# A change to a kernel

A Trainium2 kernel in raw Bass. Each change is traced through the code before it is run; then its result is given, and at the end why.

## The inputs

From the reference program:

~~~python
kernel_name = 'mk_dlrm_tower_d1_rec_r8_851d7a'
~~~

The reference program's inputs, by name, type and shape:

~~~text
dense_ctx: float32 [2048, 16]
ids: int32 [2048, 40]
tbl_0: float32 [1000, 64]
tbl_1: float32 [12500, 64]
tbl_2: float32 [1250, 64]
tbl_3: float32 [1250, 64]
tbl_4: float32 [125000, 64]
tbl_5: float32 [12500, 64]
tbl_6: float32 [12500, 64]
tbl_7: float32 [1000, 64]
tbl_8: float32 [125000, 64]
tbl_9: float32 [12500, 64]
tbl_10: float32 [1000, 64]
tbl_11: float32 [1000, 64]
tbl_12: float32 [1000, 64]
tbl_13: float32 [125000, 64]
tbl_14: float32 [1000, 64]
tbl_15: float32 [1250, 64]
tbl_16: float32 [1250, 64]
tbl_17: float32 [12500, 64]
tbl_18: float32 [1000, 64]
tbl_19: float32 [1250, 64]
tbl_20: float32 [1000, 64]
tbl_21: float32 [1000, 64]
tbl_22: float32 [1250, 64]
tbl_23: float32 [12500, 64]
tbl_24: float32 [1250, 64]
tbl_25: float32 [12500, 64]
tbl_26: float32 [12500, 64]
tbl_27: float32 [1000, 64]
tbl_28: float32 [1250, 64]
tbl_29: float32 [1000, 64]
tbl_30: float32 [1000, 64]
tbl_31: float32 [1000, 64]
tbl_32: float32 [1000, 64]
tbl_33: float32 [1000, 64]
tbl_34: float32 [1000, 64]
tbl_35: float32 [1000, 64]
tbl_36: float32 [1000, 64]
tbl_37: float32 [1000, 64]
tbl_38: float32 [1000, 64]
tbl_39: float32 [1000, 64]
W_top1: float32 [796, 512]
b_top1: float32 [512]
W_top2: float32 [512, 256]
b_top2: float32 [256]
W_top3: float32 [256, 1]
L0_rec_param: float32 [64, 780, 64]
~~~

## The kernel

This version passes the check below.

~~~python
from contextlib import ExitStack
from itertools import product
import concourse.bass as bass
import numpy as np
from concourse import mybir
F32 = mybir.dt.float32
I32 = mybir.dt.int32
ALU = mybir.AluOpType
ACT = mybir.ActivationFunctionType
AX = mybir.AxisListType
P = 128
FIELDS = 40
E = 64
B = 2048
CH = 512
NCH = B // CH
BT = CH // P
DENSE = 16
H1, H2 = 512, 256
DUOS = FIELDS // 2
FIELD_AT = list(range(34, 40)) + list(range(34))
HOT = [0, 1, 2]
VOCAB = 1000
PIECES = 8
PIECE = VOCAB // PIECES
MOST = PIECE // 16 * 16
ROWS = 8
ROW_DUOS = [[0, 1, 2, 3], [4, 5, 6, 7]]
KEPT = ROW_DUOS[0] + ROW_DUOS[1]
HALVES = len(ROW_DUOS)
SIDE = ROWS // 2
SECOND = 14
BATCH = 4
SAMPLES = [(_m, 0) for _m in range(SIDE, DUOS)] + [(_m, 1) for _m in range(SECOND, DUOS)]
SAMPLES.sort()
FIELD_UNITS = []
for _m in range(DUOS):
    _done = [d for x, h in SAMPLES if x == _m for d in ROW_DUOS[h]]
    FIELD_UNITS += [("full", _m, _k) for _k in range(_m) if _k not in _done]
    if _m % 2:
        FIELD_UNITS.append(("diag", _m - 1, _m))
NF = len(FIELD_UNITS) // BATCH
NS = len(SAMPLES)
DVE_SUMS = [1, 4, 7, 9, 12, 15, 18, 20]
ACT_SUMS = [i for i in range(NS) if i not in DVE_SUMS]
EARLY = 2
LATE = 18
BATCHES = []
_made = 0
for _j in range(NF):
    BATCHES.append(("fields", _j))
    while _made < NS and (_made < EARLY if _j == 1 else _made * (NF - 2) < NS * _j - LATE):
        BATCHES.append(("samples", _made))
        _made += 1
NB = len(BATCHES)
NU = BATCH * NB
AT = {x: n for n, x in enumerate(BATCHES)}
assert NU == 200 and NF * BATCH == len(FIELD_UNITS)
QUADS = BATCH // 2
SLOTS = 16
GROUP_BATCHES = SLOTS // QUADS
FGROUPS = -(-NF // GROUP_BATCHES)
SGROUPS = -(-NS * 2 * ROWS // P)
PER_GROUP = P // (2 * ROWS)
GROUPS = [("fields", 0), ("samples", 0), ("fields", 1), ("samples", 1), ("fields", 2), ("samples", 2), ("fields", 3)]
NG = len(GROUPS)
GROUP_NO = {x: n for n, x in enumerate(GROUPS)}
assert NG == FGROUPS + SGROUPS
DENSE_ROW = 2 * (NF * QUADS - (FGROUPS - 1) * SLOTS)
assert DENSE_ROW + DENSE <= 32
SUM_PLACES = 2
RING = 3
PROD = 6
DPROD = 5
APROD = 6
SLACK = 1
LAYER_BATCHES = (9, 14, 19, 24, 29, 35, 41)
RAW = 4
STAGE = 4
ZS = 9
TURN = 10
LEAD = 12
FIRST_LEAD = 4
FIRST = {}
LAST = {}
for _b, (_kind, _x) in enumerate(BATCHES):
    for _i in range(BATCH):
        _u = BATCH * _b + _i
        if _kind == "fields":
            _used = FIELD_UNITS[BATCH * _x + _i][1:]
            for _d in _used:
                LAST[_d] = _u
        else:
            _used = SAMPLES[_x][:1]
            LAST[_used[0]] = _u
        for _d in range(max(_used) + 1):
            FIRST.setdefault(_d, _u)
SUM_AT = {}
for _c in range(NCH):
    for _b, (_kind, _x) in enumerate(BATCHES):
        if _kind == "fields" and (_c, _x) != (NCH - 1, NF - 1):
            _next = BATCHES[(_b + 1) % NB][0]
            SUM_AT[NU * _c + BATCH * _b + (6 if _next == "samples" else 5)] = (_c, _x)
def apart(at):
    return not any(at - 4 <= x <= at for x in SUM_AT)
AUX_AT = {}
DUO_AT = {}
_at = -TURN
_early = min(FIRST[_d] - TURN * _d for _d in range(DUOS))
for _c in range(NCH):
    for _d in range(DUOS):
        _at = max(_at + TURN - 1, NU * _c + TURN * _d + _early - (LEAD if _c else FIRST_LEAD))
        _at = max(0, min(_at, NU * _c + FIRST[_d]))
        DUO_AT[_c, _d] = _at
        if _at < NU * _c + FIRST[_d] - 4:
            DUO_AT[_c, _d] = next((_at + u for u in (0, 1, -1, 2, -2, 3) if apart(_at + u)), _at)
        AUX_AT.setdefault(DUO_AT[_c, _d], []).append(("duo", _c, _d))
def clear(at):
    return not any(at - 5 < x < at + 4 for x in AUX_AT)
def place(at, use):
    AUX_AT.setdefault(next((u for u in range(at, at + 12) if clear(u)), at), []).append(use)
BACK_AT = (3, 5, 6)
for _at, _d in zip(BACK_AT, HOT):
    AUX_AT.setdefault(_at, []).append(("back", 0, _d))
LAYERS = [("h1", 0), ("h1", 1), ("h1", 2), ("h1", 3), ("h2", 0), ("h2", 1), ("y", 0)]
for _c in range(NCH - 1):
    for _b, (_x, _n) in zip(LAYER_BATCHES, LAYERS):
        place(NU * (_c + 1) + BATCH * _b, (_x, _c, _n))
REDUCE_AT = {}
ROOM = {"h1": 5, "h2": 3}
_waiting = []
for _n in range(NCH * NU):
    _c, _u = divmod(_n, NU)
    _kind, _x = BATCHES[_u // BATCH]
    if _kind == "samples" and _x in DVE_SUMS:
        _waiting.append((_c, _x, _u % BATCH))
    _room = (_n in SUM_AT) + sum(ROOM.get(x[0], 0) for x in AUX_AT.get(_n + 1, ()))
    if _n == NCH * NU - 1 or len(_waiting) == DPROD:
        _room = max(_room, len(_waiting) if _n == NCH * NU - 1 else 1)
    for _ in range(min(_room, len(_waiting))):
        REDUCE_AT.setdefault(_n, []).append(_waiting.pop(0))
ACT_AT = {}
_at = 0
for _c in range(NCH):
    for _i in ACT_SUMS:
        for _t in range(BATCH):
            _at = max(_at + 3, 4 * (NB * _c + AT["samples", _i] + 1) + 2 * _t + SLACK)
            ACT_AT.setdefault(_at // 4, []).append((_c, _i, _t))
_last = {}
for _n, _sums in ACT_AT.items():
    for _c, _i, _t in _sums:
        _last[_c, _i // PER_GROUP] = max(_last.get((_c, _i // PER_GROUP), 0), BATCH * _n + 6)
for _n, _sums in REDUCE_AT.items():
    for _c, _i, _t in _sums:
        _last[_c, _i // PER_GROUP] = max(_last.get((_c, _i // PER_GROUP), 0), _n + 4)
for _c, _g in sorted(_last):
    if (_c, _g) != (NCH - 1, SGROUPS - 1):
        place(_last[_c, _g], ("turn", _c, _g))
AUX = [x for at in sorted(AUX_AT) for x in AUX_AT[at]]
AUX_NO = {x: n for n, x in enumerate(AUX)}
PLACE = {}
FREED = {}
_until = []
for _c in range(NCH):
    for _d in range(0, DUOS, 2):
        _free = [n for n, last in enumerate(_until) if last + RING + 1 < DUO_AT[_c, _d]]
        _n = _free[0] if _free else len(_until)
        FREED[_c, _d] = _until[_n] if _free else None
        _until[_n : _n + 1] = [NU * _c + max(LAST[_d], LAST[_d + 1])]
        PLACE[_c, _d], PLACE[_c, _d + 1] = 2 * _n, 2 * _n + 1
PLACES = 2 * len(_until)
GATHERS = [(_c, _d) for _c in range(NCH) for _d in range(DUOS) if _c or _d not in HOT]
STAGED = [x for x in GATHERS if x[1] not in KEPT]
def pair_index(r, c):
    return r * (2 * FIELDS - 1 - r) // 2 + c - r - 1
def fm_mlp_kernel(nc, dense_t, ids_t, hot_ids, tables, param_b, W1g, b1t, W2t, b2t, W3t, out):
    out_v = out.rearrange("(a n) o -> a (n o)", n=CH)
    with ExitStack() as ctx:
        def sb(name, shape, dt=F32):
            return ctx.enter_context(nc.sbuf_tensor(name, shape, dt))
        def sem(name):
            return ctx.enter_context(nc.semaphore(name))
        ident = sb("ident", [P, P])
        sel = sb("sel", [P, 62])
        idx = sb("idx", [P, NCH, FIELDS, BT], I32)
        kept = sb("kept", [P, 2, HALVES, BT, SIDE * P])
        stage = sb("stage", [P, STAGE, BT, P])
        emb = sb("emb", [P, PLACES, CH])
        raw = sb("raw", [P, RAW, BATCH * P])
        prod = sb("prod", [P, PROD, 2, CH])
        act_prod = sb("act_prod", [P, APROD, 2, CH])
        dve_prod = sb("dve_prod", [P, DPROD, 2, CH])
        sums = sb("sums", [P, BT, SUM_PLACES * P])
        z = sb("z", [P, ZS, CH])
        W1 = sb("W1", [P, NG, H1])
        W2 = sb("W2", [P, H1 // P, H2])
        W3 = sb("W3", [P, H2 // P])
        b1 = sb("b1", [P, H1 // P])
        b2 = sb("b2", [P, H2 // P])
        h1 = sb("h1", [P, H1 // P, CH])
        h2 = sb("h2", [P, H2 // P, CH])
        y_out = h1[0:1, 0, :]
        codes = sb("codes", [P, PIECES])
        ring = ctx.enter_context(nc.psum_tensor("ring", [P, RING, 2, CH], F32))
        z_ps = ctx.enter_context(nc.psum_tensor("z_ps", [P, CH], F32))
        aux = ctx.enter_context(nc.psum_tensor("aux", [P, CH], F32))
        first_idx_loaded = sem("first_idx_loaded")
        idx_loaded = sem("idx_loaded")
        ids_loaded = sem("ids_loaded")
        ids_cast = sem("ids_cast")
        rows_made = sem("rows_made")
        ids_spread = sem("ids_spread")
        hot_loaded = [sem(f"hot_loaded{i}") for i in range(len(HOT))]
        codes_made = sem("codes_made")
        hot_made = sem("hot_made")
        hot_used = sem("hot_used")
        consts_loaded = sem("consts_loaded")
        consts_made = sem("consts_made")
        ident_zero = sem("ident_zero")
        sel_zero = sem("sel_zero")
        sums_zero = sem("sums_zero")
        pool_waited = sem("pool_waited")
        kept_gathered = [[sem(f"kept_gathered{i}_{j}") for j in range(len(KEPT))] for i in range(2)]
        stage_gathered = [sem(f"stage_gathered{i}") for i in range(STAGE)]
        raw_loaded = [sem(f"raw_loaded{i}") for i in range(RAW)]
        unit_ready = sem("unit_ready")
        prod_done = sem("prod_done")
        act_reduced = sem("act_reduced")
        dve_reduced = sem("dve_reduced")
        group_summed = sem("group_summed")
        z_saved = sem("z_saved")
        dense_loaded = sem("dense_loaded")
        aux_ready = sem("aux_ready")
        aux_saved = sem("aux_saved")
        tail_ready = sem("tail_ready")
        tail_saved = sem("tail_saved")
        stored = sem("stored")
        def staged(c, d):
            if d in KEPT:
                half, at = divmod(KEPT.index(d), SIDE)
                return kept[:, c % 2, half, :, P * at : P * at + P], kept_gathered[c % 2][KEPT.index(d)], (
                    c // 2 - (d in HOT and c % 2 == 0)
                )
            n = STAGED.index((c, d))
            return stage[:, n % STAGE, :, :], stage_gathered[n % STAGE], n // STAGE
        def hot_table(j, side):
            at = j * 2 * CH + side * PIECES * E
            return act_prod.rearrange("p a b n -> p (a b n)")[0:PIECE, at : at + PIECES * E]
        hot_ids_i = h1.bitcast(I32)[0 : 2 * len(HOT), 2, :]
        hot_ids_f = h1[0 : 2 * len(HOT), 3, :]
        hot_rows = h1[0 : 2 * len(HOT), 0:2, :].rearrange("p a n -> p (a n)").rearrange("p (j n) -> p j n", n=P)
        def spread_id(j, side):
            return ring[:, j, side, :]
        def one_hot(side, k):
            return (kept[0:PIECE, 1, k // BT, k % BT, :], z[0:PIECE, k, :])[side]
        def z_place(c, kind, g):
            return (NG * c + GROUP_NO[kind, g]) % ZS
        def z_tenant(c, kind, g):
            return (NG * c + GROUP_NO[kind, g] - ZS) // NG
        def sampled(c, i, t):
            by = DVE_SUMS if i in DVE_SUMS else ACT_SUMS
            return BT * (len(by) * c + by.index(i)) + t
        def group_end(c, by, g):
            return BT * (len(by) * c + sum(1 for i in by if i < PER_GROUP * (g + 1)))
        def sums_place(c, g):
            return P * ((SGROUPS * c + g) % SUM_PLACES)
        def sums_of(c, i):
            at = sums_place(c, i // PER_GROUP) + 2 * ROWS * (i % PER_GROUP)
            return slice(at, at + 2 * ROWS)
        def sums_tenant(c, i):
            return divmod(SGROUPS * c + i // PER_GROUP - SUM_PLACES, SGROUPS)
        def h1_bank(m):
            return ring[:, (NCH * NU - RING + m // 2) % RING, m % 2, :]
        def h2_bank(m):
            return ring[:, (NCH * NU - 1) % RING, m, :]
        block = ctx.enter_context(nc.Block())
        @block.sync
        def _(sp):
            def load_weights(n):
                if n >= RAW:
                    sp.wait_ge(unit_ready, BATCH * (n - RAW + 1))
                sp.dma_start(raw[:, n % RAW, :], param_b[n % NB]).then_inc(raw_loaded[n % RAW], 16)
            def load_dense(c):
                sp.wait_ge(z_saved, FGROUPS * (c + 1))
                sp.dma_start(
                    z[DENSE_ROW : DENSE_ROW + DENSE, z_place(c, "fields", FGROUPS - 1), :],
                    dense_t[:, CH * c : CH * c + CH],
                ).then_inc(dense_loaded, 16)
            sp.dma_start(idx[:, 0, :, :], ids_t[:, 0, :, :]).then_inc(first_idx_loaded, 16)
            sp.dma_start(hot_ids_i, hot_ids).then_inc(ids_loaded, 16)
            for j, d in enumerate(HOT):
                for side in range(2):
                    whole = tables[2 * d + side].rearrange("(p k) e -> p (k e)", k=PIECES)
                    for at, to in ((0, MOST), (MOST, PIECE)):
                        sp.dma_start(hot_table(j, side)[at:to], whole[at:to]).then_inc(hot_loaded[j], 16)
            for n in range(RAW):
                load_weights(n)
            sp.dma_start(idx[:, 1:, :, :], ids_t[:, 1:, :, :]).then_inc(idx_loaded, 16)
            for n in range(RAW, 3 * RAW):
                load_weights(n)
            sp.dma_start(b1[:], b1t).then_inc(consts_loaded, 16)
            sp.dma_start(b2[:], b2t).then_inc(consts_loaded, 16)
            sp.dma_start(W3[:], W3t).then_inc(consts_loaded, 16)
            sp.dma_start(W1[:], W1g).then_inc(consts_loaded, 16)
            sp.dma_start(W2[:], W2t).then_inc(consts_loaded, 16)
            for n in range(3 * RAW, NCH * NB):
                load_weights(n)
                if n >= NB and n % NB == RAW + 1:
                    load_dense(n // NB - 1)
            load_dense(NCH - 1)
        @block.gpsimd
        def _(pool):
            pool.memset(ident[:], 0.0).then_inc(ident_zero, 1)
            pool.wait_ge(ident_zero, 1)
            pool.affine_select(
                out=ident[:], in_=ident[:], compare_op=ALU.not_equal, fill=1.0, base=0, pattern=[[-1, P]],
                channel_multiplier=1,
            ).then_inc(consts_made, 1)
            pool.iota(
                codes[:], pattern=[[1, PIECES]], base=0, channel_multiplier=PIECES, allow_small_or_imprecise_dtypes=True
            ).then_inc(codes_made, 1)
            pool.wait_ge(first_idx_loaded, 16)
            pool.sem_inc(pool_waited, 1)
            for n, (c, d) in enumerate(GATHERS):
                to, landed, times = staged(c, d)
                if n == DUOS - len(HOT):
                    pool.wait_ge(idx_loaded, 16)
                    pool.wait_ge(aux_ready, AUX_NO["duo", 0, HOT[-1]] + 1)
                if d in KEPT:
                    if c >= 2:
                        pool.wait_ge(prod_done, NU * (c - 2) + BATCH * (AT["samples", NS - 1] + 1))
                elif STAGED.index((c, d)) >= STAGE:
                    tenant = STAGED[STAGED.index((c, d)) - STAGE]
                    pool.wait_ge(aux_ready, AUX_NO["duo", tenant[0], tenant[1]] + 1)
                for i, (f, t) in enumerate(product((2 * d, 2 * d + 1), range(BT))):
                    if n and i == 0:
                        _, landed_last, times_last = staged(*GATHERS[n - 1])
                        pool.wait_ge(landed_last, 16 * 2 * BT * (times_last + 1))
                        pool.sem_inc(pool_waited, 1)
                    pool.indirect_dma_start(
                        to[:, t, E * (f % 2) : E * (f % 2) + E], None, tables[f],
                        bass.IndirectOffsetOnAxis(ap=idx[:, c, f, t : t + 1], axis=0),
                    ).then_inc(landed, 16)
        @block.scalar
        def _(act):
            def save_aux(kind, c, n):
                act.wait_ge(aux_ready, AUX_NO[kind, c, n] + 1)
                if kind == "duo":
                    if n % 2 == 0 and FREED[c, n] is not None:
                        act.wait_ge(prod_done, FREED[c, n] + 1)
                    act.activation(emb[:, PLACE[c, n], :], aux[:], ACT.Copy).then_inc(aux_saved, 1)
                elif kind == "back":
                    act.activation(staged(c, n)[0], aux.rearrange("p (t n) -> p t n", n=P), ACT.Copy).then_inc(aux_saved, 1)
                elif kind == "turn":
                    if z_tenant(c, "samples", n) >= 0:
                        act.wait_ge(aux_ready, AUX_NO["h1", z_tenant(c, "samples", n), H1 // P - 1] + 1)
                    act.activation(z[:, z_place(c, "samples", n), :], aux[:], ACT.Copy).then_inc(aux_saved, 1)
                elif kind == "h1":
                    if (c, n) == (0, 0):
                        act.wait_ge(consts_loaded, 16 * 5)
                    elif n == 0:
                        act.wait_ge(stored, 16 * c)
                    act.activation(h1[:, n, :], aux[:], ACT.Relu, bias=b1[:, n : n + 1]).then_inc(aux_saved, 1)
                elif kind == "h2":
                    act.activation(h2[:, n, :], aux[:], ACT.Relu, bias=b2[:, n : n + 1]).then_inc(aux_saved, 1)
                else:
                    act.activation(y_out, aux[0:1, :], ACT.Copy).then_inc(aux_saved, 1)
                    act.wait_ge(aux_saved, AUX_NO[kind, c, n] + 1)
                    act.dma_start(out_v[c : c + 1, :], y_out).then_inc(stored, 16)
            def save_z(c, g):
                act.wait_ge(group_summed, FGROUPS * c + g + 1)
                if z_tenant(c, "fields", g) >= 0:
                    act.wait_ge(aux_ready, AUX_NO["h1", z_tenant(c, "fields", g), H1 // P - 1] + 1)
                act.activation(z[:, z_place(c, "fields", g), :], z_ps[:], ACT.Copy).then_inc(z_saved, 1)
            def reduce(c, i, t):
                tenant = sums_tenant(c, i)
                if tenant[0] < 0:
                    act.wait_ge(sums_zero, 1)
                else:
                    act.wait_ge(aux_ready, AUX_NO["turn", tenant[0], tenant[1]] + 1)
                act.wait_ge(prod_done, NU * c + BATCH * AT["samples", i] + t + 1)
                for j in range(2 * ROWS):
                    at = E * (j % ROWS)
                    part = act_prod[:, sampled(c, i, t) % APROD, j // ROWS, at : at + E]
                    at = sums_of(c, i).start + j
                    op = act.activation(part, part, ACT.Copy, accum_out=sums[:, t, at : at + 1])
                op.then_inc(act_reduced, 1)
            for n in range(NCH * NB):
                for x in ACT_AT.get(n, ()):
                    reduce(*x)
                for u in range(BATCH * n, BATCH * n + BATCH):
                    for kind, c, i in AUX_AT.get(u, ()):
                        save_aux(kind, c, i)
                    if u in SUM_AT:
                        c, j = SUM_AT[u]
                        if j % GROUP_BATCHES == GROUP_BATCHES - 1 or j == NF - 1:
                            save_z(c, j // GROUP_BATCHES)
            last = NCH - 1
            for n in range(NCH * NB, max(ACT_AT) + 1):
                for x in ACT_AT.get(n, ()):
                    reduce(*x)
            save_z(last, FGROUPS - 1)
            act.wait_ge(tail_ready, 1)
            act.wait_ge(stored, 16 * last)
            act.activation(z[:, z_place(last, "samples", SGROUPS - 1), :], aux[:], ACT.Copy).then_inc(tail_saved, 1)
            for m in range(H1 // P):
                act.wait_ge(tail_ready, 1 + m + 1)
                act.activation(h1[:, m, :], h1_bank(m), ACT.Relu, bias=b1[:, m : m + 1]).then_inc(
                    tail_saved, 1
                )
            for m in range(H2 // P):
                act.wait_ge(tail_ready, 1 + H1 // P + m + 1)
                act.activation(h2[:, m, :], h2_bank(m), ACT.Relu, bias=b2[:, m : m + 1]).then_inc(tail_saved, 1)
            act.wait_ge(tail_ready, 1 + H1 // P + H2 // P + 1)
            act.activation(y_out, aux[0:1, :], ACT.Copy).then_inc(tail_saved, 1)
            act.wait_ge(tail_saved, 1 + H1 // P + H2 // P + 1)
            act.dma_start(out_v[last : last + 1, :], y_out).then_inc(stored, 16)
            act.wait_ge(stored, 16 * NCH)
        @block.vector
        def _(dve):
            def reduce(c, i, t):
                tenant = sums_tenant(c, i)
                if tenant[0] < 0:
                    dve.wait_ge(sums_zero, 1)
                else:
                    dve.wait_ge(aux_ready, AUX_NO["turn", tenant[0], tenant[1]] + 1)
                dve.wait_ge(prod_done, NU * c + BATCH * AT["samples", i] + t + 1)
                made = dve_prod[:, sampled(c, i, t) % DPROD, :, :].rearrange("p a (j e) -> p (a j) e", e=E)
                dve.tensor_reduce(sums[:, t, sums_of(c, i)], made, AX.X, ALU.add).then_inc(dve_reduced, 1)
            dve.wait_ge(consts_made, 1)
            dve.tensor_copy(
                hot_rows, ident[0 : 2 * len(HOT), 0:8].unsqueeze(2).to_broadcast([2 * len(HOT), 8, P])
            ).then_inc(rows_made, 1)
            dve.wait_ge(ids_loaded, 16)
            dve.tensor_copy(hot_ids_f, hot_ids_i).then_inc(ids_cast, 1)
            dve.memset(sel[:], 0.0).then_inc(sel_zero, 1)
            dve.wait_ge(sel_zero, 1)
            dve.memset(sel[0:E, 30:31], 1.0).then_inc(consts_made, 1)
            dve.memset(sel[E:P, 31:32], 1.0).then_inc(consts_made, 1)
            dve.wait_ge(codes_made, 1)
            for j in range(len(HOT)):
                for k, side in product(range(PIECES), range(2)):
                    i = 2 * k + side
                    if j and i == 2 * PIECES - 1:
                        dve.wait_ge(aux_ready, AUX_NO["duo", 0, HOT[j - 1]] + 1)
                    elif j:
                        dve.wait_ge(hot_used, (2 * PIECES - 1) * (j - 1) + i + 1)
                    if k == 0:
                        dve.wait_ge(ids_spread, 2 * j + side + 1)
                    dve.tensor_scalar(
                        one_hot(side, k), spread_id(j, side)[0:PIECE], codes[0:PIECE, k : k + 1], None, ALU.is_equal
                    ).then_inc(hot_made, 1)
            dve.memset(sums[:], 0.0).then_inc(sums_zero, 1)
            for n in range(NCH * NU):
                c, u = divmod(n, NU)
                kind, x = BATCHES[u // BATCH]
                t = u % BATCH
                dve.wait_ge(unit_ready, n + 1)
                if kind == "fields":
                    shape, m, k = FIELD_UNITS[BATCH * x + t]
                    if shape == "full":
                        by = emb[:, PLACE[c, k] : PLACE[c, k] + 1, :].to_broadcast([P, 2, CH])
                    else:
                        by = emb[:, PLACE[c, m] : PLACE[c, m] + 2, :]
                    to = prod[:, (BATCH * (NF * c + x) + t) % PROD, :, :]
                else:
                    by = kept[:, c % 2, SAMPLES[x][1], t : t + 1, :].to_broadcast([P, 2, CH])
                    if (c, x, t) == (0, 0, 0):
                        dve.wait_ge(aux_saved, AUX_NO["back", 0, HOT[-1]] + 1)
                    made = sampled(c, x, t)
                    if x in ACT_SUMS:
                        if made >= APROD:
                            dve.wait_ge(act_reduced, made - APROD + 1)
                        to = act_prod[:, made % APROD, :, :]
                    else:
                        if made >= DPROD:
                            dve.wait_ge(dve_reduced, made - DPROD + 1)
                        to = dve_prod[:, made % DPROD, :, :]
                dve.tensor_tensor(to, ring[:, n % RING, :, :], by, ALU.mult).then_inc(prod_done, 1)
                for x in REDUCE_AT.get(n, ()):
                    reduce(*x)
        @block.tensor
        def _(pe):
            def layer1(to, c, m, groups):
                for g in groups:
                    mm = pe.matmul(
                        to, W1[:, g, P * m : P * m + P], z[:, (NG * c + g) % ZS, :], start=(g == 0), stop=(g == NG - 1)
                    )
                return mm
            def layer2(to, m, groups):
                for g in groups:
                    mm = pe.matmul(
                        to, W2[:, g, P * m : P * m + P], h1[:, g, :], start=(g == 0), stop=(g == H1 // P - 1)
                    )
                return mm
            def layer3(to, groups):
                for g in groups:
                    mm = pe.matmul(to, W3[:, g : g + 1], h2[:, g, :], start=(g == 0), stop=(g == H2 // P - 1))
                return mm
            def turn_sums(c, g):
                pe.wait_ge(act_reduced, group_end(c, ACT_SUMS, g))
                pe.wait_ge(dve_reduced, group_end(c, DVE_SUMS, g))
                for t in range(BT):
                    mm = pe.transpose(aux[:, P * t : P * t + P], sums[:, t, sums_place(c, g) : sums_place(c, g) + P], ident[:])
                return mm
            def spare_bank(kind, c, n):
                no = AUX_NO[kind, c, n]
                if no:
                    pe.wait_ge(aux_saved, no)
                if kind == "duo" and c == 0 and n in HOT:
                    j = HOT.index(n)
                    pe.wait_ge(hot_loaded[j], 16 * 4)
                    for k, side in product(range(PIECES), range(2)):
                        pe.wait_ge(hot_made, 2 * (PIECES * j + k) + side + 1)
                        mm = pe.matmul(
                            aux[E * side : E * side + E, :], hot_table(j, side)[:, E * k : E * k + E],
                            one_hot(side, k), start=(k == 0), stop=(k == PIECES - 1),
                        )
                        if (k, side) != (PIECES - 1, 1):
                            mm.then_inc(hot_used, 1)
                elif kind == "duo":
                    source, landed, times = staged(c, n)
                    pe.wait_ge(landed, 16 * 2 * BT * (times + 1))
                    for t in range(BT):
                        mm = pe.transpose(aux[:, P * t : P * t + P], source[:, t, :], ident[:])
                elif kind == "back":
                    for t in range(BT):
                        mm = pe.transpose(
                            aux[:, P * t : P * t + P], emb[:, PLACE[c, n], P * t : P * t + P], ident[:]
                        )
                elif kind == "turn":
                    mm = turn_sums(c, n)
                elif kind == "h1":
                    if n == 0:
                        pe.wait_ge(consts_loaded, 16 * 5)
                        pe.wait_ge(dense_loaded, 16 * (c + 1))
                    mm = layer1(aux[:], c, n, range(NG))
                elif kind == "h2":
                    mm = layer2(aux[:], n, range(H1 // P))
                else:
                    mm = layer3(aux[0:1, :], range(H2 // P))
                mm.then_inc(aux_ready, 1)
            def make_unit(n):
                c, u = divmod(n, NU)
                kind, x = BATCHES[u // BATCH]
                t = u % BATCH
                at = n // BATCH
                if t == 0:
                    pe.wait_ge(raw_loaded[at % RAW], 16 * (at // RAW + 1))
                newest = max([d for d in range(DUOS) if FIRST[d] == u], default=0)
                if newest:
                    pe.wait_ge(aux_saved, AUX_NO["duo", c, newest] + 1)
                if n >= RING:
                    pe.wait_ge(prod_done, n - RING + 1)
                if kind == "fields":
                    shape, m, k = FIELD_UNITS[BATCH * x + t]
                    odd = m if shape == "full" else k
                    w = raw[:, at % RAW, P * t : P * t + P]
                    pe.matmul(ring[:, n % RING, 0, :], w[0:E], emb[0:E, PLACE[c, m], :], start=True, stop=True)
                    pe.matmul(
                        ring[:, n % RING, 1, :], w[E:P], emb[E:P, PLACE[c, odd], :], start=True, stop=True
                    ).then_inc(unit_ready, 1)
                else:
                    columns = emb[:, PLACE[c, SAMPLES[x][0]], P * t : P * t + P]
                    pe.matmul(ring[:, n % RING, 0, :], columns[0:E], raw[0:E, at % RAW, :], start=True, stop=True)
                    pe.matmul(
                        ring[:, n % RING, 1, :], columns[E:P], raw[E:P, at % RAW, :], start=True, stop=True
                    ).then_inc(unit_ready, 1)
            def sum_batch(c, j):
                pe.wait_ge(prod_done, NU * c + BATCH * (AT["fields", j] + 1))
                g = j // GROUP_BATCHES
                if j % GROUP_BATCHES == 0 and c + g:
                    pe.wait_ge(z_saved, FGROUPS * c + g)
                for i in range(QUADS):
                    slot = (QUADS * j + i) % SLOTS
                    for q in range(4):
                        mm = pe.matmul(
                            z_ps[32 * q : 32 * q + 32, :], sel[:, 30 - 2 * slot : 62 - 2 * slot],
                            prod[:, (BATCH * (NF * c + j) + 2 * i + q // 2) % PROD, q % 2, :],
                            start=(slot == 0), stop=(slot == SLOTS - 1 or (j == NF - 1 and i == QUADS - 1)),
                        )
                if j % GROUP_BATCHES == GROUP_BATCHES - 1 or j == NF - 1:
                    mm.then_inc(group_summed, 1)
            pe.wait_ge(rows_made, 1)
            pe.wait_ge(ids_cast, 1)
            for j, side in product(range(len(HOT)), range(2)):
                pe.matmul(spread_id(j, side), hot_rows[:, 2 * j + side, :], hot_ids_f, start=True, stop=True).then_inc(
                    ids_spread, 1
                )
            pe.wait_ge(consts_made, 3)
            for n in range(NCH * NU):
                for kind, c, i in AUX_AT.get(n, ()):
                    spare_bank(kind, c, i)
                make_unit(n)
                if n in SUM_AT:
                    sum_batch(*SUM_AT[n])
            last = NCH - 1
            pe.wait_ge(z_saved, FGROUPS * NCH - 1)
            pe.wait_ge(aux_saved, len(AUX))
            for m in range(H1 // P - 1):
                if m == 0:
                    pe.wait_ge(prod_done, NCH * NU - 2)
                elif m == 1:
                    sum_batch(last, NF - 1)
                layer1(h1_bank(m), last, m, range(NG - 2))
            turn_sums(last, SGROUPS - 1).then_inc(tail_ready, 1)
            m = H1 // P - 1
            layer1(h1_bank(m), last, m, range(NG - 2))
            pe.wait_ge(tail_saved, 1)
            pe.wait_ge(dense_loaded, 16 * NCH)
            for m in range(H1 // P):
                layer1(h1_bank(m), last, m, range(NG - 2, NG)).then_inc(tail_ready, 1)
            for m in range(H2 // P):
                if m == 0:
                    for g in range(H1 // P):
                        pe.wait_ge(tail_saved, 1 + g + 1)
                        mm = layer2(h2_bank(m), m, [g])
                else:
                    mm = layer2(h2_bank(m), m, range(H1 // P))
                mm.then_inc(tail_ready, 1)
            for g in range(H2 // P):
                pe.wait_ge(tail_saved, 1 + H1 // P + g + 1)
                mm = layer3(aux[0:1, :], [g])
            mm.then_inc(tail_ready, 1)
def kernel(**inputs):
    import concourse.bacc as bacc
    from concourse.bass_utils import run_bass_kernel_spmd
    nc = bacc.Bacc("TRN2", target_bir_lowering=False, num_devices=1)
    W = {k: np.asarray(v) for k, v in inputs.items()}
    param = W["L0_rec_param"]
    param_b = np.zeros((NB, 2, E, BATCH, 2, E), param.dtype)
    W1g = np.zeros((P, NG, H1), W["W_top1"].dtype)
    def pair(r, c):
        a, b = FIELD_AT[r], FIELD_AT[c]
        return pair_index(min(a, b), max(a, b))
    def of_pair(r, c):
        w = param[:, pair(r, c)]
        return w if FIELD_AT[r] < FIELD_AT[c] else w.T
    for b, (kind, x) in enumerate(BATCHES):
        for i, side in product(range(BATCH), range(2)):
            if kind == "samples":
                for h in range(2):
                    m, half = SAMPLES[x]
                    r, c = 2 * ROW_DUOS[half][i] + h, 2 * m + side
                    param_b[b, side, :, i, h] = of_pair(r, c)
                    g, row = divmod(2 * ROWS * x + ROWS * side + 2 * i + h, P)
                    W1g[row, GROUP_NO["samples", g]] = W["W_top1"][pair(r, c)]
                continue
            shape, m, k = FIELD_UNITS[BATCH * x + i]
            q, j = divmod(2 * (BATCH * x + i) + side, 4)
            g, slot = divmod(q, SLOTS)
            for h in range(2):
                row = 32 * j + 2 * slot + h
                if shape == "full":
                    r, c = 2 * k + h, 2 * m + side
                    param_b[b, side, :, i, h] = of_pair(r, c)
                elif side == 0 and h == 1:
                    r, c = 2 * m, 2 * m + 1
                    param_b[b, side, :, i, h] = of_pair(r, c).T
                elif side == 1 and h == 0:
                    r, c = 2 * k, 2 * k + 1
                    param_b[b, side, :, i, h] = of_pair(r, c)
                else:
                    continue
                W1g[row, GROUP_NO["fields", g]] = W["W_top1"][pair(r, c)]
    W1g[DENSE_ROW : DENSE_ROW + DENSE, NG - 1] = W["W_top1"][-DENSE:]
    ids = W["ids"][:, FIELD_AT]
    hot_fields = [2 * d + side for d in HOT for side in range(2)]
    arrays = {
        "dense_t": np.ascontiguousarray(W["dense_ctx"].T),
        "ids_t": np.ascontiguousarray(ids.reshape(NCH, BT, P, FIELDS).transpose(2, 0, 3, 1)),
        "hot_ids": np.ascontiguousarray(ids[:CH, hot_fields].T),
        "param_b": param_b.reshape(NB, P, BATCH * P),
        "W1g": W1g,
        "b1t": np.ascontiguousarray(W["b_top1"].reshape(H1 // P, P).T),
        "W2t": np.ascontiguousarray(W["W_top2"].reshape(H1 // P, P, H2).transpose(1, 0, 2)),
        "b2t": np.ascontiguousarray(W["b_top2"].reshape(H2 // P, P).T),
        "W3t": np.ascontiguousarray(W["W_top3"].reshape(H2 // P, P).T),
    }
    for f in range(FIELDS):
        arrays[f"tbl_{f}"] = np.ascontiguousarray(W[f"tbl_{f}"])
    ap = {
        name: nc.dram_tensor(name, a.shape, mybir.dt.from_np(a.dtype), kind="ExternalInput").ap()
        for name, a in arrays.items()
    }
    out = nc.dram_tensor("out", (B, 1), F32, kind="ExternalOutput").ap()
    tables = [ap[f"tbl_{f}"] for f in FIELD_AT]
    fm_mlp_kernel(
        nc, ap["dense_t"], ap["ids_t"], ap["hot_ids"], tables, ap["param_b"], ap["W1g"], ap["b1t"], ap["W2t"],
        ap["b2t"], ap["W3t"], out,
    )
    r = run_bass_kernel_spmd(nc, [arrays], core_ids=[0])
    return r.results[0]["out"]
~~~

## The check

Each version is built for the chip and then run in the instruction-level simulator with its race detector on. The run must end, and the outputs must be finite and agree with the reference within bounds. A version can fail by a data race, a semaphore race, a deadlock, NaN or inf, wrong values, a read of memory that it has not written, or a refusal by the build. The simulator fills memory that was never written with NaN and refuses most reads of bytes that still belong to an earlier tile.

## Change 1, to the kernel above

~~~diff
--- before.py
+++ after.py
@@ -20,6 +20,7 @@
 DUOS = FIELDS // 2
 FIELD_AT = list(range(34, 40)) + list(range(34))
 HOT = [0, 1, 2]
+ACT_ONES = [2, 5, 8, 11, 14]
 VOCAB = 1000
 PIECES = 8
 PIECE = VOCAB // PIECES
@@ -201,6 +202,7 @@
         h2 = sb("h2", [P, H2 // P, CH])
         y_out = h1[0:1, 0, :]
         codes = sb("codes", [P, PIECES])
+        less = sb("less", [P, PIECES])
         ring = ctx.enter_context(nc.psum_tensor("ring", [P, RING, 2, CH], F32))
         z_ps = ctx.enter_context(nc.psum_tensor("z_ps", [P, CH], F32))
         aux = ctx.enter_context(nc.psum_tensor("aux", [P, CH], F32))
@@ -212,7 +214,10 @@
         ids_spread = sem("ids_spread")
         hot_loaded = [sem(f"hot_loaded{i}") for i in range(len(HOT))]
         codes_made = sem("codes_made")
-        hot_made = sem("hot_made")
+        codes_negated = sem("codes_negated")
+        dve_ones = sem("dve_ones")
+        act_ones = sem("act_ones")
+        act_offs = sem("act_offs")
         hot_used = sem("hot_used")
         consts_loaded = sem("consts_loaded")
         consts_made = sem("consts_made")
@@ -246,9 +251,12 @@
         def hot_table(j, side):
             at = j * 2 * CH + side * PIECES * E
             return act_prod.rearrange("p a b n -> p (a b n)")[0:PIECE, at : at + PIECES * E]
-        hot_ids_i = h1.bitcast(I32)[0 : 2 * len(HOT), 2, :]
-        hot_ids_f = h1[0 : 2 * len(HOT), 3, :]
-        hot_rows = h1[0 : 2 * len(HOT), 0:2, :].rearrange("p a n -> p (a n)").rearrange("p (j n) -> p j n", n=P)
+        def hot_side(side):
+            return slice(E * side, E * side + len(HOT))
+        hot_ids_i = h1.bitcast(I32)[:, 2, :]
+        hot_ids_f = h1[:, 3, :]
+        hot_rows = h1[:, 0, :].rearrange("p (j n) -> p j n", n=P)
+        ones_tmp = h2[0:PIECE, 0, :]
         def spread_id(j, side):
             return ring[:, j, side, :]
         def one_hot(side, k):
@@ -287,7 +295,8 @@
                     dense_t[:, CH * c : CH * c + CH],
                 ).then_inc(dense_loaded, 16)
             sp.dma_start(idx[:, 0, :, :], ids_t[:, 0, :, :]).then_inc(first_idx_loaded, 16)
-            sp.dma_start(hot_ids_i, hot_ids).then_inc(ids_loaded, 16)
+            for side in range(2):
+                sp.dma_start(hot_ids_i[hot_side(side)], hot_ids[side]).then_inc(ids_loaded, 16)
             for j, d in enumerate(HOT):
                 for side in range(2):
                     whole = tables[2 * d + side].rearrange("(p k) e -> p (k e)", k=PIECES)
@@ -385,12 +394,30 @@
                     at = sums_of(c, i).start + j
                     op = act.activation(part, part, ACT.Copy, accum_out=sums[:, t, at : at + 1])
                 op.then_inc(act_reduced, 1)
+            act.wait_ge(codes_negated, 1)
+            for j in range(len(HOT)):
+                for m, i in enumerate(ACT_ONES):
+                    k, side = divmod(i, 2)
+                    n = len(ACT_ONES) * j + m
+                    act.wait_ge(ids_spread, 2 * j + side + 1)
+                    if n:
+                        act.wait_ge(act_ones, n)
+                    act.activation(
+                        ones_tmp, spread_id(j, side)[0:PIECE], ACT.Abs, bias=less[0:PIECE, k : k + 1]
+                    ).then_inc(act_offs, 1)
+                    if j:
+                        act.wait_ge(hot_used, (2 * PIECES - 1) * (j - 1) + i + 1)
+                    act.wait_ge(act_offs, n + 1)
+                    act.activation(one_hot(side, k), ones_tmp, ACT.Relu, bias=1.0, scale=-1.0).then_inc(act_ones, 1)
+                if j:
+                    save_aux("duo", 0, HOT[j - 1])
             for n in range(NCH * NB):
                 for x in ACT_AT.get(n, ()):
                     reduce(*x)
                 for u in range(BATCH * n, BATCH * n + BATCH):
                     for kind, c, i in AUX_AT.get(u, ()):
-                        save_aux(kind, c, i)
+                        if (kind, c) != ("duo", 0) or i not in HOT[:-1]:
+                            save_aux(kind, c, i)
                     if u in SUM_AT:
                         c, j = SUM_AT[u]
                         if j % GROUP_BATCHES == GROUP_BATCHES - 1 or j == NF - 1:
@@ -428,19 +455,25 @@
                 made = dve_prod[:, sampled(c, i, t) % DPROD, :, :].rearrange("p a (j e) -> p (a j) e", e=E)
                 dve.tensor_reduce(sums[:, t, sums_of(c, i)], made, AX.X, ALU.add).then_inc(dve_reduced, 1)
             dve.wait_ge(consts_made, 1)
-            dve.tensor_copy(
-                hot_rows, ident[0 : 2 * len(HOT), 0:8].unsqueeze(2).to_broadcast([2 * len(HOT), 8, P])
-            ).then_inc(rows_made, 1)
-            dve.wait_ge(ids_loaded, 16)
-            dve.tensor_copy(hot_ids_f, hot_ids_i).then_inc(ids_cast, 1)
+            for side in range(2):
+                rows = hot_side(side)
+                dve.tensor_copy(
+                    hot_rows[rows], ident[rows, E * side : E * side + BT].unsqueeze(2).to_broadcast([len(HOT), BT, P])
+                ).then_inc(rows_made, 1)
+            dve.wait_ge(ids_loaded, 16 * 2)
+            for side in range(2):
+                dve.tensor_copy(hot_ids_f[hot_side(side)], hot_ids_i[hot_side(side)]).then_inc(ids_cast, 1)
             dve.memset(sel[:], 0.0).then_inc(sel_zero, 1)
             dve.wait_ge(sel_zero, 1)
             dve.memset(sel[0:E, 30:31], 1.0).then_inc(consts_made, 1)
             dve.memset(sel[E:P, 31:32], 1.0).then_inc(consts_made, 1)
             dve.wait_ge(codes_made, 1)
+            dve.tensor_scalar(less[:], codes[:], -1.0, None, ALU.mult).then_inc(codes_negated, 1)
             for j in range(len(HOT)):
                 for k, side in product(range(PIECES), range(2)):
                     i = 2 * k + side
+                    if i in ACT_ONES:
+                        continue
                     if j and i == 2 * PIECES - 1:
                         dve.wait_ge(aux_ready, AUX_NO["duo", 0, HOT[j - 1]] + 1)
                     elif j:
@@ -449,7 +482,7 @@
                         dve.wait_ge(ids_spread, 2 * j + side + 1)
                     dve.tensor_scalar(
                         one_hot(side, k), spread_id(j, side)[0:PIECE], codes[0:PIECE, k : k + 1], None, ALU.is_equal
-                    ).then_inc(hot_made, 1)
+                    ).then_inc(dve_ones, 1)
             dve.memset(sums[:], 0.0).then_inc(sums_zero, 1)
             for n in range(NCH * NU):
                 c, u = divmod(n, NU)
@@ -511,7 +544,12 @@
                     j = HOT.index(n)
                     pe.wait_ge(hot_loaded[j], 16 * 4)
                     for k, side in product(range(PIECES), range(2)):
-                        pe.wait_ge(hot_made, 2 * (PIECES * j + k) + side + 1)
+                        i = 2 * k + side
+                        if i in ACT_ONES:
+                            pe.wait_ge(act_ones, len(ACT_ONES) * j + ACT_ONES.index(i) + 1)
+                        else:
+                            before = sum(1 for x in ACT_ONES if x < i)
+                            pe.wait_ge(dve_ones, (2 * PIECES - len(ACT_ONES)) * j + i - before + 1)
                         mm = pe.matmul(
                             aux[E * side : E * side + E, :], hot_table(j, side)[:, E * k : E * k + E],
                             one_hot(side, k), start=(k == 0), stop=(k == PIECES - 1),
@@ -581,12 +619,12 @@
                         )
                 if j % GROUP_BATCHES == GROUP_BATCHES - 1 or j == NF - 1:
                     mm.then_inc(group_summed, 1)
-            pe.wait_ge(rows_made, 1)
-            pe.wait_ge(ids_cast, 1)
+            pe.wait_ge(rows_made, 2)
+            pe.wait_ge(ids_cast, 2)
             for j, side in product(range(len(HOT)), range(2)):
-                pe.matmul(spread_id(j, side), hot_rows[:, 2 * j + side, :], hot_ids_f, start=True, stop=True).then_inc(
-                    ids_spread, 1
-                )
+                pe.matmul(
+                    spread_id(j, side), hot_rows[hot_side(side), j, :], hot_ids_f[hot_side(side)], start=True, stop=True
+                ).then_inc(ids_spread, 1)
             pe.wait_ge(consts_made, 3)
             for n in range(NCH * NU):
                 for kind, c, i in AUX_AT.get(n, ()):
@@ -669,7 +707,7 @@
     arrays = {
         "dense_t": np.ascontiguousarray(W["dense_ctx"].T),
         "ids_t": np.ascontiguousarray(ids.reshape(NCH, BT, P, FIELDS).transpose(2, 0, 3, 1)),
-        "hot_ids": np.ascontiguousarray(ids[:CH, hot_fields].T),
+        "hot_ids": np.ascontiguousarray(ids[:CH, hot_fields].reshape(CH, len(HOT), 2).transpose(2, 1, 0)),
         "param_b": param_b.reshape(NB, P, BATCH * P),
         "W1g": W1g,
         "b1t": np.ascontiguousarray(W["b_top1"].reshape(H1 // P, P).T),
~~~

### Trace

1. The diff, hunk by hunk.
   - `ACT_ONES = [2, 5, 8, 11, 14]` is added.
   - `less` [P, 8] is added in SBUF.
   - `hot_made` is replaced by `dve_ones` and `act_ones`. `codes_negated` and `act_offs` are new.
   - The views `hot_ids_i`, `hot_ids_f` and `hot_rows` move within `h1` to partitions 0:3 and 64:67. `ones_tmp` is `h2[0:125, 0, :]`.
   - SP loads `hot_ids` with two DMAs.
   - ACT gains a prologue that makes 5 of every 16 one-hots and saves duos 0 and 1. Its main loop skips those two saves.
   - DVE splits the rows and casts by side, makes `less`, and skips the ACT indices.
   - PE waits on two counters instead of one, and the spread matmuls have K=3.
   - The host reshapes `hot_ids`.

2. Host layout. Columns are ordered (d, side), so `reshape(CH, 3, 2).transpose(2, 1, 0)` gives [2, 3, 512]. `hot_ids[side][j]` is then the ids of field 2·HOT[j]+side. The two DMAs fill partitions 0:3 and 64:67 and add 32. DVE waits `ids_loaded, 16 * 2`, the full total, so sharing one semaphore is safe.

3. Spread operands. `hot_rows` is [128, 4, 128]. Side 1 copies `ident[64:67, 64:68]` broadcast over 128, so row q, column j is 1 only where q = j. The matmul contracts three rows starting at 0 or 64, with both operands on the same partitions, and writes id j to all 128 output partitions. Every operand row read is written: rows by `rows_made` 2, ids by `ids_cast` 2. The six outputs are six separate 2 KiB banks, so different row tiles never share a bank.

4. One-hot arithmetic. `codes[p,k]` is 8p+k and `less` is its negative. Abs gives |id−code|, and Relu with scale −1 and bias 1 gives 1 at equality and 0 at every integer distance of 1 or more. Ids below 1000 are exact. `less` is written before its first read: DVE waits `codes_made` and increments `codes_negated`, and ACT waits on that. Abs and Relu are ordinary activations. The Trainium skill says that ACTIVATE takes its bias as an immediate or a per-partition pointer, so both forms are plausible; how the builder materialises `bias=1.0` is not printed.

5. Counters. DVE makes 11 per j. For i=0, 3 and 15 at j=0 the PE waits are 1, 3 (3−1+1) and 11 (15−5+1). At j=2, i=15 it is 33, the total. ACT makes 5 per j: i=2 at j=0 waits 1, and i=14 at j=2 waits 15. Each counter is incremented by one engine only.

6. Reuse of one-hot slots. Does ACT overwrite a slot that PE still reads? For j=1, i=2 ACT waits `hot_used` 3; PE increments after matmuls 0, 1 and 2, so slot 2 has been read. For j=2, i=14 the wait is 15+15 = 30, the last increment of duo 1. Index 15, which has no `hot_used` increment, remains with DVE and `aux_ready`. This closes.

7. `ones_tmp`. Abs number n waits `act_ones, n`, so the previous Relu has read. Relu waits `act_offs, n + 1`, so Abs has landed. The later write of `h2` by ACT follows `aux_ready` of much later work, which follows `act_ones` 15 on PE. Ordered.

8. Does the prologue deadlock with the saves? `FIRST[0]=FIRST[1]=0` and `FIRST[2]=2`, so `DUO_AT` is 0, 0, 2, and the backs sit at 3, 5, 6. AUX numbers 0, 1, 2 are duos 0, 1, 2. ACT makes j=0, then j=1, which needs only `hot_used` up to 15 from duo 0, then saves duo 0. PE's duo 1 waits `aux_saved` 1, satisfied by that save. ACT's j=2 needs up to 30 from duo 1, then ACT saves duo 1. Unit 0 waits `aux_saved` 2, which then arrives. DVE's j=2 waits on the same progress. No cycle.

9. Skipped saves. The main loop skips exactly `("duo", 0)` with i in `HOT[:-1]`, which is 0 and 1. Duo 2 is saved at u=2. The first ACT reductions have `_at` at least 13, thus batch 3, so save order equals AUX order and every `aux_saved` count keeps its meaning.

10. Reuse of the ring. Unit 0 overwrites slot 0 while DVE may still be at j=2, in slot 2. Slot 0's readers all finished before duo 0's matmuls ended, through `dve_ones` and `act_ones`; slot 1's finish before duo 1's matmuls end. Unit 2 comes after duo 2, which waited for all j=2 one-hots. No write meets a live reader.

11. Two readers of one bank. DVE at i=0 and ACT at i=2 both read `spread_id(0, 0)`, and nothing orders them. The Trainium skill's PSUM page says that ScalarE and VectorE reading the same bank and quadrant at once raises `PSUM_COLLISION`, reads against reads included. On the chip this is a real hazard, present for all six banks. Whether the simulator's detector counts two reads as a conflict is not printed. The bytes are unchanged by either reader, so an ordinary race between them does not exist. This stays open as the main risk.

12. Other owners of the slots. One-hots sit in `kept[:, 1]` and `z` places 0 to 7. The c=1 gathers and every `z` save come after `aux_ready` of duo 2, as the pool wait and ACT's own save of duo 2 show. `hot_rows` and the ids in `h1` are overwritten by the first layer only after those matmuls. ACT itself waits for `ids_spread` 6, so that closes too.

13. Space. `less` adds 32 bytes per partition. Without `emb` the fixed buffers come to 175,416 bytes, and `emb` grows in 4,096-byte steps. Against about 208 KiB, the usable limit, the remainder modulo 4,096 is a few hundred bytes. A base that fits therefore has room for 32 more, small paddings included.

14. Weighing. Waits, counts, values and initialisation all close. The riskiest new access is ACT's Abs read of `spread_id(j, side)`; its ordering against the ring's next write is closed by `pe.wait_ge(act_ones, ...)`. The remaining threat is the unordered DVE and ACT reads of one bank, which would fail as a bank conflict only if the detector reports read against read. The forecast is a pass, with B as the alternative.

Verdict before the run: it passes the check (chance of passing: 67 in 100).

### Result

The version failed with a data race.

~~~text
PsumBankConflict: PSUM bank conflict (core 0): Activation READ(ring) and the earlier DVE READ(ring) both use PSUM bank 0, partitions 0-31, and nothing orders them: the earlier instruction is DVE instruction #17 and engine Activation is only synchronized with DVE instructions through #8.
Prior Instruction I-7032 : DVE TensorScalarPtr out=[dt.float32@kept_set+7168:[[8192, 125], [1, 512]]] in=[dt.float32@ring_set:[[3072, 125], [1, 512]], dt.float32@codes_set+6:[[8, 125], [1, 1]]] op0=AluOpType.is_equal reverse0=False op1=AluOpType.bypass reverse1=False apply_transpose=False is_tensor_scalar_addr=False is_scalar_tensor_tensor=False is_tensor_tensor_scan=False negate_second_output=False  update:S[dve_ones]++1
Current Instruction I-2553 : ACT Activation wait:S[ids_spread]>=1 out=[dt.float32@h2_set:[[1024, 125], [1, 512]]] in=[dt.float32@ring_set:[[3072, 125], [1, 512]], dt.float32@less_set+1:[[8, 125], [1, 1]], 1, 0] func=ActivationFunctionType.Abs  update:S[act_offs]++1
~~~

## Why change 1 failed

Another version passed the same check. Against the failing version:

~~~diff
--- before.py
+++ after.py
@@ -20,7 +20,7 @@
 DUOS = FIELDS // 2
 FIELD_AT = list(range(34, 40)) + list(range(34))
 HOT = [0, 1, 2]
-ACT_ONES = [2, 5, 8, 11, 14]
+ACT_ONES = [3, 5, 9, 11, 15]
 VOCAB = 1000
 PIECES = 8
 PIECE = VOCAB // PIECES
@@ -218,6 +218,7 @@
         dve_ones = sem("dve_ones")
         act_ones = sem("act_ones")
         act_offs = sem("act_offs")
+        act_ids_copied = sem("act_ids_copied")
         hot_used = sem("hot_used")
         consts_loaded = sem("consts_loaded")
         consts_made = sem("consts_made")
@@ -256,7 +257,10 @@
         hot_ids_i = h1.bitcast(I32)[:, 2, :]
         hot_ids_f = h1[:, 3, :]
         hot_rows = h1[:, 0, :].rearrange("p (j n) -> p j n", n=P)
-        ones_tmp = h2[0:PIECE, 0, :]
+        def act_ids(j):
+            return dve_prod[0:PIECE, j, 1, :]
+        def act_tmp(n):
+            return dve_prod[0:PIECE, n % 2, 0, :]
         def spread_id(j, side):
             return ring[:, j, side, :]
         def one_hot(side, k):
@@ -394,22 +398,29 @@
                     at = sums_of(c, i).start + j
                     op = act.activation(part, part, ACT.Copy, accum_out=sums[:, t, at : at + 1])
                 op.then_inc(act_reduced, 1)
+            for j in range(len(HOT)):
+                act.wait_ge(ids_spread, 2 * j + 2)
+                act.activation(act_ids(j), spread_id(j, 1)[0:PIECE], ACT.Copy).then_inc(act_ids_copied, 1)
+            act.wait_ge(act_ids_copied, len(HOT))
             act.wait_ge(codes_negated, 1)
-            for j in range(len(HOT)):
-                for m, i in enumerate(ACT_ONES):
-                    k, side = divmod(i, 2)
-                    n = len(ACT_ONES) * j + m
-                    act.wait_ge(ids_spread, 2 * j + side + 1)
-                    if n:
-                        act.wait_ge(act_ones, n)
-                    act.activation(
-                        ones_tmp, spread_id(j, side)[0:PIECE], ACT.Abs, bias=less[0:PIECE, k : k + 1]
-                    ).then_inc(act_offs, 1)
-                    if j:
-                        act.wait_ge(hot_used, (2 * PIECES - 1) * (j - 1) + i + 1)
-                    act.wait_ge(act_offs, n + 1)
-                    act.activation(one_hot(side, k), ones_tmp, ACT.Relu, bias=1.0, scale=-1.0).then_inc(act_ones, 1)
-                if j:
+            for n in range(len(HOT) * len(ACT_ONES) + 1):
+                if n < len(HOT) * len(ACT_ONES):
+                    j, m = divmod(n, len(ACT_ONES))
+                    k = ACT_ONES[m] // 2
+                    if n >= 2:
+                        act.wait_ge(act_ones, n - 1)
+                    act.activation(act_tmp(n), act_ids(j), ACT.Abs, bias=less[0:PIECE, k : k + 1]).then_inc(act_offs, 1)
+                if n == 0:
+                    continue
+                j, m = divmod(n - 1, len(ACT_ONES))
+                i = ACT_ONES[m]
+                if j and i == 2 * PIECES - 1:
+                    act.wait_ge(aux_ready, AUX_NO["duo", 0, HOT[j - 1]] + 1)
+                elif j:
+                    act.wait_ge(hot_used, (2 * PIECES - 1) * (j - 1) + i + 1)
+                act.wait_ge(act_offs, n)
+                act.activation(one_hot(1, i // 2), act_tmp(n - 1), ACT.Relu, bias=1.0, scale=-1.0).then_inc(act_ones, 1)
+                if j and m == 0:
                     save_aux("duo", 0, HOT[j - 1])
             for n in range(NCH * NB):
                 for x in ACT_AT.get(n, ()):
@@ -478,8 +489,10 @@
                         dve.wait_ge(aux_ready, AUX_NO["duo", 0, HOT[j - 1]] + 1)
                     elif j:
                         dve.wait_ge(hot_used, (2 * PIECES - 1) * (j - 1) + i + 1)
-                    if k == 0:
-                        dve.wait_ge(ids_spread, 2 * j + side + 1)
+                    if k == 0 and side == 0:
+                        dve.wait_ge(ids_spread, 2 * j + 1)
+                    elif k == 0:
+                        dve.wait_ge(act_ids_copied, j + 1)
                     dve.tensor_scalar(
                         one_hot(side, k), spread_id(j, side)[0:PIECE], codes[0:PIECE, k : k + 1], None, ALU.is_equal
                     ).then_inc(dve_ones, 1)
~~~

The message names two reads of `spread_id(0, 0)`, PSUM bank 0.

The ACT instruction has `less_set+1`, so k=1: the first Abs, i=2, j=0. It waits only `ids_spread` 1, after `codes_negated` 1.

DVE instructions before the one-hots number eight: two row copies, two casts, three memsets and `less`. `codes_negated` therefore orders ACT after #8. The next nine one-hots are i = 0, 1, 3, 4, 6, 7, 9, 10, 12, so #17 is i=12, which matches `codes_set+6` and side 0. Nothing orders it against the Abs.

The message applies the bank rule to two reads. The Trainium skill's PSUM page agrees: ScalarE and VectorE reading one bank and quadrant together collide, and readers mostly get wrong data. On the chip, the two reads can return wrong data whenever they overlap.

The repair cures it. `ACT_ONES` becomes all odd, so ACT never touches side-0 banks here. ACT copies each `spread_id(j, 1)` once into `act_ids(j)` in SBUF, and DVE waits `act_ids_copied, j + 1` before its first side-1 read. The Abs then reads SBUF. In the original kernel only DVE read these banks in this phase.

The trace in hindsight. Step 11 found the right bank and the right engines: DVE and ACT both reading `spread_id(0, 0)`, with i=0 against i=2 as its example where the message has i=12 against i=2. It cited the rule "reads against reads included". It then left the matter open with "Whether the simulator's detector counts two reads as a conflict is not printed", and step 14 turned that into a pass.

The doubt it let decide the forecast was whether, for the detector, a bank conflict needs a write. With every side of the hazard traced in step 11 and no ordering wait found, the forecast should have been a failure.

Step 14 named the right access, the Abs read, and the right remaining threat. The line it quotes, `pe.wait_ge(act_ones, ...)`, does protect the ring from the next PE write, but says nothing about DVE reading the same bank. The space sum in step 13 (175,416 and a remainder of a few hundred bytes), the counters and the save order recount correctly.

To carry over. When a change moves part of the reading of a PSUM bank from VectorE to ScalarE, look for a semaphore between the two engines' reads of each bank and quadrant; two unordered reads are already a conflict.
